# A change to a kernel

A Trainium2 kernel in raw Bass. Each change is traced through the code before it is run; then its result is given, and at the end why.

## The inputs

From the reference program:

~~~python
kernel_name = 'mk_decoder_postln_d1_seqx_r4_0fdf3f'
~~~

The reference program's inputs, by name, type and shape:

~~~text
x: float32 [8, 512, 256]
ctx_512: float32 [8, 1024, 128]
L0_attn_W_qkv: float32 [256, 3072]
L0_attn_RF: float32 [16, 64, 64]
L0_attn_W_out: float32 [1024, 256]
L0_attn_b_out: float32 [256]
L0_xattn_Wk: float32 [256, 256]
L0_xattn_bk: float32 [256]
L0_xattn_Wq: float32 [256, 256]
L0_xattn_bq: float32 [256]
L0_xattn_Wv: float32 [256, 256]
L0_xattn_bv: float32 [256]
L0_xattn_Wck: float32 [128, 256]
L0_xattn_bck: float32 [256]
L0_xattn_Wcq: float32 [256, 256]
L0_xattn_bcq: float32 [256]
L0_xattn_Wcv: float32 [128, 256]
L0_xattn_bcv: float32 [256]
L0_xattn_Wp: float32 [256, 256]
L0_xattn_bp: float32 [256]
L0_ffn_gate_w: float32 [8, 256]
L0_ffn_gate_b: float32 [8]
L0_ffn_w1: float32 [8, 1024, 256]
L0_ffn_b1: float32 [8, 1024]
L0_ffn_w2: float32 [8, 256, 1024]
L0_ffn_b2: float32 [8, 256]
~~~

## The kernel

This version passes the check below. Parts that the changes do not touch are left out, as marked.

~~~python
import numpy as np
import concourse.bass as bass
from concourse import mybir
from contextlib import ExitStack
F32 = mybir.dt.float32
F32R = mybir.dt.float32r
BF16 = mybir.dt.bfloat16
I32 = mybir.dt.int32
U32 = mybir.dt.uint32
ALU = mybir.AluOpType
ACT = mybir.ActivationFunctionType
AX = mybir.AxisListType
P = 128
B, T, C = 8, 512, 256
NT = T // P
KC = C // P
LH, LD = 16, 64
LR = LH * LD
NPAIR = LH // 2
QUAD = 32
NQ = P // QUAD
XH, XD = 16, 16
TC_, CC = 1024, 128
NTC = TC_ // P
E, HID = 8, 1024
# ... lines 26 to 28 left out
SCALE = float(1.0 / np.sqrt(XD))
NEG = -1e30
LOWEST = -3.0e38
HROW = 4 * XD
MROW = HROW // NT
ZW = 32
# ... lines 35 to 51 left out
JN = {name: n for n, (name, _, _, _) in enumerate(JOBS)}
WHO = {name: who for name, who, _, _ in JOBS}
SLOT = {name: slot for name, _, slot, _ in JOBS}
FORMER = {name: former for name, _, _, former in JOBS}
HALF = {"x1a": 0, "x1b": 1, "qc1": 0, "q1": 1, "proj0": 0, "proj1": 1}
ACT_AT = {name: sum(who in "AB" for _, who, _, _ in JOBS[:n + 1]) for name, n in JN.items()}
DVE_AT = {name: sum(who in "DB" for _, who, _, _ in JOBS[:n + 1]) for name, n in JN.items()}
N_ACT, N_DVE = ACT_AT["kf3"], DVE_AT["kf3"]
STAGED = {"kc0": (0, 0, ("qc1", "q1")), "kc1": (1, 0, ("q0", "k1")), "qc0": (0, 0, ("kc0",)), "q0": (1, 0, ("kc1",)),
# ... lines 61 to 63 left out
ST = {n: 16 * (2 if n[0] == "q" else 1) for n in STAGED}
HB = 2
PAIRS = XH // HB
SLOTS = 5
EARLY = 2
BANK = 512
NEARC, NEAR = 4 * 16, 8 * 16
CROSS_AT = {p: sum(16 if q == 0 else 32 for q in range(p % SLOTS, p + 1, SLOTS)) for p in range(PAIRS)}
SELF_AT = {p: sum(0 if q == 0 else 32 for q in range(p % SLOTS, p + 1, SLOTS)) for p in range(PAIRS)}
CROSS = [max(CROSS_AT[p] for p in range(i, PAIRS, SLOTS)) for i in range(SLOTS)]
SELF = [max(SELF_AT[p] for p in range(i, PAIRS, SLOTS)) for i in range(SLOTS)]
MAX_SELF = [[(3, 0)], [(2, 0), (0, 384)], [(1, 0)]]
EXP_SELF = [[(0, 0)], [(1, 0), (3, 384)], [(2, 0)]]
NSELF = len(EXP_SELF)
NU = NSELF + NTC
E_COLS = [512, 512, 256] + [BANK] * NTC
NMU = 2 * NT + len(MAX_SELF)
MBANKS = 3
# ... lines 82 to 88 stand in the diff
def head_half(j, a):
    half = a ^ SWAP[j % 4 // 2]
    return slice(half * LD, (half + 1) * LD)
FIRST_PARTS = [("v", 1, 3), ("qc1", 0, 3), ("q1", 0, 3), ("k1", 0, 3),
# ... lines 93 to 139 stand in the diff
def reciprocals_later():
    order = [e for e in ORDER if e[0] in ("max", "turn")]
    for p in range(PAIRS - 1):
        at = order.index(("turn", p, 0))
        order.insert(min(at + 1 + LATER, order.index(("turn", p + 1, 0))), order[at])
        del order[at]
    return order
DVE_ORDER = reciprocals_later()
RING = [e for e in ORDER if e[0] in ("max", "row", "turn")]
RING_AT = {e: n for n, e in enumerate(RING)}
NRING, NRED = len(RING), sum(e[0] == "max" for e in RING) + 1
LAST_TURN = ("turn", PAIRS - 1, 0)
RED_AT = {e: sum(f[0] == "max" or f == LAST_TURN for f in RING[:n + 1]) for n, e in enumerate(RING)}
NEXP = PAIRS * NU
TILE = 128
# ... lines 155 to 161 stand in the diff
BLANKS = 3
GROUP = 512 // TILE
assert NTILE * TILE >= B * T + E * (TILE - 1) - (TILE - 1)
def decoder(nc, x, xT, ctxT, wqkT, wv_l, rf, w_out, b_out, wk, bk, wq, bq, wv, bv, wck, bck, wcq, bcq,
            wcv, bcv, wp, bp, gate_wT, gate_b, w1T, b1p, w2T, b2, ident_d, mask_qk, mask_kq, sel_d, fold_d,
            tri_d, iota_d, number_d, out, nb=B):
    xs = nc.dram_tensor("xs", [NTILE, TILE, CR], F32, kind="Internal").ap()
    ctx = ExitStack()
    with ctx:
        ident = ctx.enter_context(nc.sbuf_tensor("ident", [P, P], F32))
        eid = ctx.enter_context(nc.sbuf_tensor("eid", [P, NTILE], I32))
        s_moved = ctx.enter_context(nc.semaphore("s_moved"))
        s_w2 = ctx.enter_context(nc.semaphore("s_w2"))
        s_w = [ctx.enter_context(nc.semaphore(f"s_w{i}")) for i in range(2)]
        b1s = [ctx.enter_context(nc.sbuf_tensor(f"b1s{i}", [P, NHC], F32)) for i in range(2)]
        with nc.sbuf_tensor("w2s", [P, E * NHC * C], F32) as w2s, \
                nc.sbuf_tensor("w1s0", [P, KC, HID], F32) as w1s0, nc.sbuf_tensor("w1s1", [P, KC, HID], F32) as w1s1:
            pass
# ... lines 180 to 184 left out
def attentions(nc, x, xT, ctxT, wqkT, wv_l, rf, w_out, b_out, wk, bk, wq, bq, wv, bv, wck, bck,
               wcq, bcq, wcv, bcv, wp, bp, gate_wT, gate_b, w2T, ident_d, mask_qk, mask_kq, sel_d, fold_d,
               tri_d, iota_d, number_d, ident, eid, w2s, w1s, b1s, w1T, b1p, s_moved, s_w2, s_w, xs, nb):
    scr_k = {name: nc.dram_tensor(f"scr_{name}", [PAIRS, HB, XD, 2, w], F32, kind="Internal").ap()
             for name, w in (("k", T), ("kc", TC_))}
    scr_q = {name: nc.dram_tensor(f"scr_{name}", [PAIRS, HB, XD, 2, 2, T], F32, kind="Internal").ap()
             for name in ("q", "qc")}
    ctx = ExitStack()
    with ctx:
        def sb(name, shape, dt=F32):
            return ctx.enter_context(nc.sbuf_tensor(name, shape, dt))
# ... lines 196 to 202 left out
        zt = sb("zt", [P, 2 * NT * HB, VW])
        sb("spare", [P, (NT - 1) * P - 2 * NT * HB * VW])
# ... lines 205 to 213 left out
        hk.append(sb("hk4", [P, T + TC_], F32R))
# ... lines 215 to 217 left out
        es = sb("es", [P, ERING, HB * BANK])
# ... lines 219 to 264 left out
        hq.append(sb("hq4", [P, 2 * T], F32R))
        craw = [sb(f"craw{i}", [P, NT, HB, 3]) for i in range(2)]
        minus = sb("minus", [P, 2], F32R)
        minus_f = sb("minus_f", [P, 2])
        inblock = sb("inblock", [P, NT])
        zk = sb("zk", [P, 2, T // 2])
        rec = sb("rec", [P, 2 * NT * HB])
        yn = sb("yn", [P, 2 * NT * HB, XD])
        y_s = sb("y_s", [P, NT, C])
        psum01 = y_s[:].rearrange("p i c -> p (i c)")
        psum23 = r_s[:].rearrange("p i c -> p (i c)")
        yT_s = g_s[:, :, 0:T]
        lg = sb("lg", [P, NT, E])
        lmax = sb("lmax", [P, NT])
        lw = sb("lw", [P, NT, E])
        tri = sb("tri", [P, P], BF16)
        ones = sb("ones", [P, P], BF16)
        onehot = sb("onehot", [P, NT, E], BF16)
# ... lines 283 to 295 stand in the diff
        used = sb("used", [P, 1])
        anew = sb("anew", [P, E])
        apart = sb("apart", [P, E])
        where = sb("where", [P, NT, E])
        slotf = sb("slotf", [P, NT])
        slot = sb("slot", [P, NT], U32)
        begun = kvh[:].rearrange("p j r -> p (j r)")[:, 0:NTILE * E].rearrange("p (t e) -> p t e", e=E)
        owner = sb("owner", [P, NTILE])
        newer = sb("newer", [P, NTILE])
        known = sb("known", [P, NTILE])
        ps = [ctx.enter_context(nc.psum_tensor(f"ps{i}", [P, 2 * BANK], F32)) for i in range(4)]
        eslot = [ps[2], ps[3]]
        mbank = [ps[0][:, 0:BANK], ps[0][:, BANK:2 * BANK], ps[1][:, 0:BANK]]
        zbank = ps[1][:, BANK:2 * BANK]
        s_const = sem("s_const")
        s_wqk = [sem(f"s_wqk{n}") for n in range(4)]
        s_zrf = sem("s_zrf")
        s_rf = sem("s_rf")
# ... lines 314 to 341 left out
        s_av = sem("s_av")
# ... lines 343 to 346 left out
        s_keep = sem("s_keep")
# ... lines 348 to 359 left out
        def cur(b, per, k):
            return b * per + (per + k)
# ... lines 362 to 367 left out
        NZ = NTILE * TILE // (P * BLANKS)
        assert NZ * P * BLANKS == NTILE * TILE
        @block.sync
        def _(sp):
# ... lines 372 to 393 left out
            const(iota[:], iota_d)
# ... lines 395 to 408 left out
            for n, src in enumerate((bk, bck, bq, bcq)):
                sp.dma_start(bias_c[:, n, :], src.rearrange("(k p) -> p k", p=P),
                             allow_slow_non_contiguous=True).then_inc(s_const, 16)
            for n, src in enumerate((bv, bcv)):
                sp.dma_start(bv_c[:, n, :], src.rearrange("(k p) -> p k", p=P),
                             allow_slow_non_contiguous=True).then_inc(s_const, 16)
            for dst, src in ((bo_bc, b_out), (bp_bc, bp), (gb_bc, gate_b)):
                const(dst[:], src.rearrange("(a c) -> a c", a=1).broadcast_to([P, dst.shape[1]]))
            sp.wait_ge(s_zsel, 1)
            for q in range(NQ):
                for dup in range(2):
                    for half in range(2):
                        row, head = q * QUAD + 4 * dup + 2 * half, 2 * (half * NQ + q)
                        sp.dma_start(sel_f[row:row + 2], sel_d[head:head + 2]).then_inc(s_sel, 16)
# ... lines 423 to 425 left out
            def near(name, done):
                stg, at, _ = STAGED[name]
                to = (hk if name[0] == "k" else hq)[0]
                col = T if name[:2] == "qc" else 0
                for n in range(2):
                    for dup in range(2):
                        row = 2 * n + dup if name[0] == "k" else 2 * dup + n
                        sp.dma_start(to[row:P:4, col:col + T].bitcast(F32), stage[0:HB * XD, stg, n, at:at + T].bitcast(F32)).then_inc(done, 16)
            def store(b, name, done=None):
                stg, at, _ = STAGED[name]
                if WHO[name] == "B":
                    sp.wait_ge(s_dve, cur(b, N_DVE, DVE_AT[name]))
                else:
                    sp.wait_ge(s_low, b * len(POOL_LOW) + (POOL_LOW.index(name) + 1))
# ... lines 440 to 443 left out
                if name[:-1] in scr_k:
                    to = scr_k[name[:-1]][half]
                    sp.dma_start(to.rearrange("p a r w t -> (p a r) w t"),
                                 stage[:, stg, :, at:at + to.shape[-1]].bitcast(F32)).then_inc(s_st[name], 16)
                else:
                    to = scr_q[name[:-1]][half]
                    for w in range(2):
                        sp.dma_start(to[:, :, :, w].rearrange("p a r d t -> (p a r) d t"),
                                     stage[:, stg, :, at:at + T].bitcast(F32)).then_inc(s_st[name], 16)
# ... lines 453 to 456 left out
            def free_slot(b, p):
                if p >= SLOTS:
                    sp.wait_ge(s_sc, cur(b, NEXP, (p - SLOTS + 1) * NU))
# ... lines 460 to 463 left out
            def load_keys(name, p, at, done):
                src = scr_k[name][p].rearrange("a r w t -> (a r w) t")
                rows, cols = src.shape
                sp.dma_start(hk[p % SLOTS][:, at:at + cols].bitcast(F32),
                             src.unsqueeze(1).broadcast_to([rows, 2, cols])).then_inc(done, 16)
            def load_queries(name, p, at, done):
                sp.dma_start(hq[p % SLOTS][:, at:at + T].bitcast(F32),
# ... lines 471 to 513 left out
            sp.wait_ge(s_av, NEXP * (nb + 1))
# ... lines 515 to 525 left out
        def _(pool):
            pool.sem_inc(s_xb, 2)
            pool.sem_inc(s_cut, PAIRS * NSELF)
            nc.gpsimd.iota(rowno[:], [[0, 1]], base=0, channel_multiplier=1).then_inc(s_rows, 1)
# ... lines 530 to 538 left out
            with pool.Fori(0, nb) as b:
# ... lines 540 to 551 left out
                for n, name in enumerate(POOL_LOW):
                    stg, at, _ = STAGED[name]
                    pool.wait_ge(s_act, cur(b, N_ACT, ACT_AT[name]))
                    nc.gpsimd.tensor_tensor(stage[:, stg, 1, at:at + T], whole[:, n, :],
                                            stage[:, stg, 0, at:at + T].bitcast(F32), ALU.subtract).then_inc(s_low, 1)
                def cut(p, n):
                    k = p * NU + n
                    pool.wait_ge(s_exp, cur(b, NEXP, k + 1))
                    pool.sem_inc(s_past, 1)
                    for j, col in EXP_SELF[n]:
                        block = es[:, k % ERING, :].rearrange("p (a c) -> p a c", a=HB)[:, :, col:col + P]
                        last = nc.gpsimd.affine_select(block, block, [[0, HB], [1, P]], ALU.is_ge, 0.0, base=0,
                                                       channel_multiplier=-1)
                    last.then_inc(s_cut, 1)
                def results(p):
                    pool.wait_ge(s_rec, b * (PAIRS - 1) + (p + 1))
                    pool.sem_inc(s_past, 1)
                    nc.gpsimd.tensor_tensor(yn[:], zt[:, :, 0:XD], rec[:].unsqueeze(2).broadcast_to([P, 2 * NT * HB, XD]),
                                            ALU.mult).then_inc(s_yn, 1)
                    pool.wait_ge(s_yn, b * (PAIRS - 1) + (p + 1))
                    pool.sem_inc(s_past, 1)
                    rows = sums_of()
                    nc.gpsimd.tensor_tensor(y_s[:, :, p * HB * XD:(p + 1) * HB * XD], rows[:, 0], rows[:, 1],
                                            ALU.add).then_inc(s_ys, 1)
                for kind, p, n in ORDER:
                    if kind == "exp" and n < NSELF:
                        cut(p, n)
                    elif kind == "turn" and p < PAIRS - 1:
# ... lines 580 to 584 left out
                for i in range(NT):
                    nc.gpsimd.indirect_dma_start(
                        xs_rows, bass.IndirectOffsetOnAxis(slot[:, i:i + 1], 0), x1[:, i, :], None,
                        bounds_check=NTILE * TILE - 1).then_inc(s_moved, 16)
# ... lines 589 to 591 left out
        def _(pe):
            mm, tr = nc.tensor.matmul, nc.tensor.transpose
            pe.sem_inc(s_ring, NRING)
            pe.sem_inc(s_sc, NEXP)
            pe.sem_inc(s_av, NEXP)
# ... lines 597 to 627 left out
            def ring_slot(b, entry):
                n = RING_AT[entry]
                if n >= MBANKS:
                    kind, p, _ = former = RING[n - MBANKS]
                    if kind == "row":
                        pe.wait_ge(s_mrow, cur(b, PAIRS, p + 1))
                    elif kind == "turn" and former != LAST_TURN:
# ... lines 635 to 638 left out
            def max_unit(b, p, m):
                n, a = divmod(m, HB)
# ... lines 641 to 650 left out
                pb, at = ring_slot(b, ("max", p, m)), slice(a * HROW, (a + 1) * HROW)
                if n >= 2 * NT:
                    for t, col in MAX_SELF[n - 2 * NT]:
                        w = (t + 1) * P
                        last = mm(pb[:, col:col + w], hq[i][at, t * P:(t + 1) * P], hk[i][at, 0:w], start=True, stop=True)
                else:
                    t, half = divmod(n, 2)
                    last = mm(pb, hq[i][at, T + t * P:T + (t + 1) * P],
                              hk[i][at, T + half * BANK:T + (half + 1) * BANK], start=True, stop=True)
                last.then_inc(s_ring, 1)
            def maxima_rows(b, p):
                pb = ring_slot(b, ("row", p, 0))
                pe.wait_ge(s_max, cur(b, PAIRS, p + 1))
                tr(pb[:, 0:P], mpad[:], ident[:]).then_inc(s_ring, 1)
            def exp_scores(b, p, n):
                i, k = p % SLOTS, p * NU + n
# ... lines 667 to 670 left out
                pe.wait_ge(s_exp, cur(b, NEXP, k - 1))
                pb = [eslot[k % 2][:, a * BANK:(a + 1) * BANK] for a in range(HB)]
                rows = [slice(a * HROW, (a + 1) * HROW) for a in range(HB)]
                w = int(n >= NSELF)
                neg = [minus[at, w:w + 1].broadcast_to([HROW, P]) for at in rows]
                turned = range(HB - 1, -1, -1)
                if n < NSELF:
                    for j, col in EXP_SELF[n]:
                        w = T - j * P
                        for a in turned:
                            mm(pb[a][:, col:col + w], hk[i][rows[a], j * P:(j + 1) * P], hq[i][rows[a], j * P:T],
                               start=True, stop=False)
                        for a in turned:
                            last = mm(pb[a][:, col:col + w], neg[a], mrow[p % 2][rows[a], j * P:T], start=False, stop=True)
                else:
                    j = n - NSELF
                    for a in turned:
                        mm(pb[a], hk[i][rows[a], T + j * P:T + (j + 1) * P], hq[i][rows[a], T:2 * T], start=True, stop=False)
                    for a in turned:
                        last = mm(pb[a], neg[a], mrow[p % 2][rows[a], :], start=False, stop=True)
                last.then_inc(s_sc, 1)
            def weigh(b, p, n):
# ... lines 693 to 699 stand in the diff
                else:
                    pe.wait_ge(s_exp, cur(b, NEXP, p * NU + n + 1))
                z = zbank[:, 0:T // 2] if own else zbank[:, T // 2:T]
                for j, col in (EXP_SELF[n] if own else [(n - NSELF, 0)]):
                    first = j if own else 0
                    for f in range(2):
                        tiles = [t for t in (f, f + 2) if t >= first]
                        if not tiles:
                            continue
                        for a in range(HB):
                            at = a * BANK + col + (tiles[0] - first) * P
                            weights = e[:, at:at + P] if len(tiles) == 1 else \
                                e[:, a * BANK + col:a * BANK + col + T].rearrange("p (c f t) -> p c f t", c=2, f=2)[:, :, f, :] \
                                if first == 0 else e[:, at:at + 3 * P].rearrange("p (c t) -> p c t", c=3)[:, 0:3:2, :]
                            row = (f * HB + a) * ZW
                            last = mm(z[row:row + VW, (2 - len(tiles)) * P:2 * P], (va if own else vca)[:, j, p * HB + a, :], weights,
                                      start=n in (0, NSELF), stop=n in (NSELF - 1, NU - 1))
# ... lines 717 to 723 stand in the diff
                        last = tr(pb[:, col:col + P], zk[:, w, c * P:(c + 1) * P], ident[:])
                last.then_inc(s_ring, 1)
            def qfeat(i):
                def fill(t, halves=(0, 1)):
                    for a in halves:
                        j = 2 * i + a
                        for c in range(KC):
                            last = mm(t[:, a * T:(a + 1) * T], wqf[:, c, j * P:(j + 1) * P],
                                      xT_s[:, c, :], start=c == 0, stop=c == KC - 1)
                    return last
                return fill
            def kfeat(i):
                def fill(t, halves=(0, 1)):
                    for half in halves:
                        for c in range(KC):
                            last = mm(t[:, half * 512:(half + 1) * 512], xT_s[:, c, i * P:(i + 1) * P],
                                      wkf[:, c, half * 512:(half + 1) * 512], start=c == 0, stop=c == KC - 1)
                    return last
# ... lines 742 to 752 left out
            for c in range(KC):
                last = mm(ps[0][:, 0:C], bv_c[:, 0, c:c + 1].broadcast_to([P, P]), wp_s[:, c, :], start=c == 0, stop=c == KC - 1)
# ... lines 755 to 757 left out
            with pe.Fori(0, nb) as b:
# ... lines 759 to 792 left out
                def kvprod(t):
                    for j in range(NPAIR):
                        for c in range(KC):
                            for a in range(2):
                                at, own = head_half(j, a), slice(j * P + a * LD, j * P + (a + 1) * LD)
                                last = mm(t[at, j * LD:(j + 1) * LD], wvl[:, c, own], g_s[:, c, own],
# ... lines 799 to 807 left out
                def mprod(k):
                    def fill(t):
                        for first in range(2):
                            for s in range(2):
                                n = 2 * s + first
                                for a in range(2):
                                    at, j = head_half(4 * k + n, a), 4 * k + n
                                    last = mm(t[a * LD:(a + 1) * LD, n * C:(n + 1) * C], kvh[at, j, :], wo[at, j, :],
# ... lines 816 to 883 left out
                def rows(src, w, tiles=range(NT)):
                    def fill(t):
                        for n, i in enumerate(tiles):
# ... lines 887 to 902 left out
                for kind, p, n in ORDER:
                    if kind == "max":
                        max_unit(b, p, n)
                    elif kind == "row":
                        maxima_rows(b, p)
                    elif kind == "exp":
                        exp_scores(b, p, n)
                    elif kind == "weigh":
                        weigh(b, p, n)
                    elif kind == "turn":
                        turn_results(b, p)
                    elif p == "v":
                        part(b, p, n, values)
                    elif p in ("qc1", "q1", "k1"):
                        job(b, p, proj({"qc1": wcq_s, "q1": wq_s, "k1": wk_s}[p], 1))
                    elif p == "qf0" and n == 0:
                        pe.wait_ge(s_x, (b + 2) * 32)
                        part(b, p, n, qfeat(0))
                    elif kind == "part":
# ... lines 922 to 925 left out
                job(b, "proj0", rows(yT_s, wp_s, (0, 1)), act="yT")
                job(b, "proj1", rows(yT_s, wp_s, (2, 3)))
# ... lines 928 to 934 left out
                    for i in range(NT):
                        for c in range(KC):
                            last = mm(t[:, i * E:(i + 1) * E], x1T[:, c, i * P:(i + 1) * P], gw_s[:, c, :],
                                      start=c == 0, stop=c == KC - 1)
                    return last
                job(b, "gate", gate, act="x2T")
                part(b, "kf2", 1, kfeat(2))
                def rank(t):
                    mm(t[:, 0:NT * E], tri[:], onehot[:].rearrange("p i e -> p (i e)"), start=True, stop=False)
                    for i in range(NT - 1):
                        mm(t[:, (i + 1) * E:NT * E], ones[:], onehot[:, i].unsqueeze(1).broadcast_to([P, NT - 1 - i, E]),
                           start=False, stop=i == NT - 2)
                    for i in range(NT):
                        last = mm(t[:, NT * E:(NT + 1) * E], ones[:], onehot[:, i], start=i == 0, stop=i == NT - 1)
                    return last
                job(b, "rank", rank, dve="gate")
                job(b, "kf3", kfeat(3))
        @block.scalar
# ... lines 953 to 959 stand in the diff
            def relu_k(i, t):
                return nc.scalar.activation(phik[:, i, :], t[:], ACT.Relu)
            for n in range(2 * NQF):
                act.wait_ge(s_early, n + 1)
                (relu_q(n, ps[n]) if n < NQF else relu_k(n - NQF, ps[n - NQF])).then_inc(s_relu, 1)
            act.wait_ge(s_relu, 2 * NQF)
            act.sem_inc(s_act, N_ACT)
            with act.Fori(0, nb) as b:
                def full(name):
                    act.wait_ge(s_tile, cur(b, NJ, JN[name] + 1))
                    if name in HALF:
                        return ps[SLOT[name]][:, HALF[name] * BANK:(HALF[name] + 1) * BANK]
                    return ps[SLOT[name]]
                t = full("g0")
                nc.scalar.activation(g_s[:, 0, :], t[:], ACT.Copy).then_inc(s_act, 1)
                def high_part(name, bias_n, m, w, last=True):
                    stg, at, before = STAGED[name]
                    t = full(name)
                    for n in before:
                        act.wait_ge(s_st[n], cur(b, ST[n], 0 if n in LAST_STAGED else ST[n]))
                    high = nc.scalar.activation(stage[:, stg, 0, at:at + w], t[:, 0:w], ACT.Identity,
# ... lines 981 to 984 left out
                nc.scalar.activation(g_s[:, 1, :], t[:], ACT.Copy).then_inc(s_act, 1)
# ... lines 986 to 988 left out
                nc.scalar.activation(kvh[:], t[:, 0:NPAIR * LD].rearrange("p (j r) -> p j r", j=NPAIR),
                                     ACT.Copy).then_inc(s_act, 1)
                for k in range(2):
                    t = full(f"m{k}")
                    nc.scalar.activation(m_s[:, 4 * k:4 * k + 4, :], t[:].rearrange("p (a c) -> p a c", a=4),
                                         ACT.Copy).then_inc(s_act, 1)
                for k in range(2):
                    t = full(f"vc{k}")
                    nc.scalar.activation(vca[:, 4 * k:4 * k + 4, :, 0:XD], t[:].rearrange("p (a h d) -> p a h d", a=4, h=XH),
                                         ACT.Copy).then_inc(s_act, 1)
                high_part("kc1", 1, 1, TC_)
                nc.scalar.activation(x1T[:, 0, :], full("x1a"), ACT.Copy).then_inc(s_act, 1)
# ... lines 1001 to 1003 left out
                def whole_part(name, bias_n):
                    t = full(name)
                    high_part(name, bias_n, 1, T, last=False)
                    nc.scalar.activation(whole[:, POOL_LOW.index(name), :], t[:, 0:T], ACT.Identity,
                                         bias=bias_c[:, bias_n, 1:2]).then_inc(s_act, 1)
                def values():
                    nc.scalar.activation(va[:, :, :, 0:XD], full("v")[:].rearrange("p (i h d) -> p i h d", i=NT, h=XH),
                                         ACT.Copy).then_inc(s_act, 1)
                def maxima_rows(p):
                    n = RING_AT["row", p, 0]
                    act.wait_ge(s_ring, cur(b, NRING, n + 1))
                    if p >= 2:
                        act.wait_ge(s_sc, cur(b, NEXP, (p - 1) * NU))
                    for t in range(NT):
                        last = nc.scalar.activation(mrow[p % 2][:, t * P:(t + 1) * P], mbank[n % MBANKS][:, 0:P],
                                                    ACT.Copy, scale=inblock[:, t:t + 1])
                    last.then_inc(s_mrow, 1)
                def exp_unit(p, n):
                    w, k = E_COLS[n], p * NU + n
                    act.wait_ge(s_sc, cur(b, NEXP, k + 1))
                    act.wait_ge(s_av, cur(b, NEXP, k + 1 - ERING))
# ... lines 1025 to 1035 stand in the diff
                    act.wait_ge(s_ys, cur(b, PAIRS, p))
                    tv = mbank[s % MBANKS].rearrange("p (n d) -> p n d", d=ZW)
                    nc.scalar.activation(zt[:], tv[:, :, 0:VW], ACT.Copy).then_inc(s_zt, 1)
                for kind, p, n in ORDER:
                    if kind == "row":
                        maxima_rows(p)
                    elif kind == "turn" and p < PAIRS - 1:
                        turned(p)
# ... lines 1044 to 1050 stand in the diff
                        act.wait_ge(s_nearc, (b + 1) * NEARC)
                        whole_part("qc1", 3)
                    elif p == "q1":
                        act.wait_ge(s_near, (b + 1) * NEAR)
                        whole_part("q1", 2)
                    elif p == "k1":
                        whole_part("k1", 0)
                    elif kind == "part" and n == 1:
                        relu_q(int(p[-1]), full(p)).then_inc(s_act, 1)
                t = full("yT")
                nc.scalar.activation(yT_s, t[:].rearrange("p (c t) -> p c t", c=KC), ACT.Copy).then_inc(s_act, 1)
                relu_q(3, full("qf3")).then_inc(s_act, 1)
                for n in LAST_STAGED:
                    act.wait_ge(s_st[n], cur(b, ST[n], ST[n]))
                for i in range(2):
                    relu_k(i, full(f"kf{i}")).then_inc(s_act, 1)
                t = full("x2T")
                nc.scalar.activation(x1T[:], t[:].rearrange("p (c t) -> p c t", c=KC), ACT.Copy).then_inc(s_act, 1)
# ... lines 1069 to 1071 left out
        def _(dve):
            v = nc.vector
            steps = [0]
# ... lines 1075 to 1088 left out
            v.memset(place[:], 0.0)
            v.memset(room[:], 0.0)
            v.memset(used[:], 0.0)
            v.memset(owner[:], 0.0)
            for e in range(E):
                v.memset(rank8[:, e:e + 1], float(E - e))
            v.memset(zk[:], 0.0).then_inc(s_setup, 1)
            dve.wait_ge(s_setup, 1)
            for n in range(BLANKS):
                last = v.memset(blank[:, n * CR + C:(n + 1) * CR], NOBODY)
            last.then_inc(s_setup, 1)
            for n, w in enumerate((wqf, wkf)):
                for c in range(KC):
                    dve.wait_ge(s_wprod, 2 * n + c + 1)
                    last = v.tensor_copy(w[:, c, :], ps[2 * n + c][:])
            last.then_inc(s_setup, 1)
            dve.wait_ge(s_const, 16 * LOADS)
            v.tensor_copy(causal[:, (NT - 1) * P:NT * P], r_s[:, 0, 0:P])
# ... lines 1107 to 1113 stand in the diff
            v.reduce_sum(inblock[:], ident[:].rearrange("p (a t c) -> p t a c", a=HB, t=NT), AX.XY)
            v.tensor_tensor(bv_c[:, 0, :], bv_c[:, 0, :], bv_c[:, 1, :], ALU.add).then_inc(s_fold, 1)
            dve.wait_ge(s_sel, 16 * SEL_DMA)
            v.tensor_copy(sel[:], sel_f).then_inc(s_setup, 1)
            dve.wait_ge(s_rows, 1)
            v.tensor_scalar(rowin[:], rowno[:], QUAD - 1, None, ALU.bitwise_and).then_inc(s_rows, 1)
            dve.wait_ge(s_rows, 2)
            v.tensor_scalar(minus[:], minus_f[:], -1.0, None, ALU.mult)
            v.tensor_scalar(lowrow[:], rowin[:], 4.0, -1.0, ALU.is_ge, ALU.mult).then_inc(s_rows, 1)
            dve.wait_ge(s_rows, 3)
            dve.wait_ge(s_early, 2 * NQF + 1)
            v.tensor_tensor(bp_bc[:], ps[0][:, 0:C], bp_bc[:], ALU.add).then_inc(s_fold, 1)
            dve.wait_ge(s_fold, 2)
            dve.sem_inc(s_dve, N_DVE)
            def other_sums(psums):
                v.tensor_tensor(psum23, phik[:, 2, :], phik[:, 3, :], ALU.add).then_inc(s_psum, 1)
                dve.wait_ge(s_psum, psums)
                v.tensor_tensor(psum01, psum01, psum23, ALU.add).then_inc(s_psum, 1)
            dve.wait_ge(s_relu, 2 * NQF)
            other_sums(2)
            with dve.Fori(0, nb) as b:
                def step(ins):
                    steps[0] += 1
                    ins.then_inc(s_dstep, 1)
                    dve.wait_ge(s_dstep, b * NSTEP + steps[0])
# ... lines 1139 to 1155 left out
                v.scalar_tensor_tensor(rT[:], rhi[:].bitcast(F32), lowrow[:, 0:1], den[:], ALU.mult, ALU.add).then_inc(s_dve, 1)
                def low_part(name, bias_n, m, w):
                    stg, at, _ = STAGED[name]
                    t = full(name)
                    dve.wait_ge(s_act, cur(b, N_ACT, ACT_AT[name]))
                    for c in range(0, w, 512):
                        last = v.scalar_tensor_tensor(stage[:, stg, 1, at + c:at + c + 512], t[:, c:c + 512],
                                                      bias_c[:, bias_n, m:m + 1],
                                                      stage[:, stg, 0, at + c:at + c + 512].bitcast(F32), ALU.add, ALU.subtract)
                    last.then_inc(s_dve, 1)
                for k in range(4):
# ... lines 1167 to 1169 left out
                    v.tensor_tensor(phiq[:, 2 * k:2 * k + 2, :], phiq[:, 2 * k:2 * k + 2, :],
                                    t[:].rearrange("p (a t) -> p a t", a=2), ALU.mult).then_inc(s_dve, 1)
# ... lines 1172 to 1194 left out
                def reduce(p, m):
                    s = RING_AT["max", p, m]
                    n, a = divmod(m, HB)
# ... lines 1198 to 1205 left out
                    else:
                        t, half = divmod(n, 2)
                        last = v.reduce_max(craw[p % 2][:, t, a:a + 1, 1 + half], pb, AX.X)
                    last.then_inc(s_red, 1)
                    if m == MAXES - 1:
                        dve.wait_ge(s_red, cur(b, NRED, RED_AT["max", p, m]))
                        if p:
                            dve.wait_ge(s_ring, cur(b, NRING, RING_AT["row", p - 1, 0] + 1))
                        rows = mpad[:].rearrange("p (a t c) -> p t a c", a=HB, t=NT)
                        v.tensor_tensor(rows[:, :, :, 0:2], craw[p % 2][:, :, :, 0:2], craw[p % 2][:, :, :, 0:3:2],
# ... lines 1216 to 1219 left out
                def last_results():
# ... lines 1221 to 1226 left out
                    v.tensor_tensor(yn[:], tv[:, :, 0:XD], rec[:].unsqueeze(2).broadcast_to([P, 2 * NT * HB, XD]),
                                    ALU.mult).then_inc(s_red, 1)
                    dve.wait_ge(s_red, cur(b, NRED, RED_AT["turn", p, 0]))
                    rows = sums_of()
                    v.tensor_tensor(y_s[:, :, p * HB * XD:(p + 1) * HB * XD], rows[:, 0], rows[:, 1], ALU.add).then_inc(s_ys, 1)
                    dve.wait_ge(s_ys, cur(b, PAIRS, p + 1))
                for kind, p, n in DVE_ORDER:
                    if kind == "max":
                        reduce(p, n)
                    elif kind == "turn" and p == PAIRS - 1:
                        last_results()
                    elif kind == "turn":
                        reciprocals(p)
                dve.wait_ge(s_xb, cur(b, 2, 2))
                residual("proj0", 0)
                residual("proj1", 1)
                layer_norm()
                t = full("gate")
                step(v.tensor_tensor(lg[:], t[:, 0:NT * E].rearrange("p (i e) -> p i e", i=NT),
                                     gb_bc[:].unsqueeze(1).broadcast_to([P, NT, E]), ALU.add))
                step(v.reduce_max(lmax[:], lg[:], AX.X))
                step(v.tensor_tensor(lw[:], lg[:], lmax[:].unsqueeze(2).broadcast_to([P, NT, E]), ALU.is_ge))
                step(v.tensor_tensor(lw[:], lw[:], rank8[:].unsqueeze(1).broadcast_to([P, NT, E]), ALU.mult))
                step(v.reduce_max(lmax[:], lw[:], AX.X))
                v.tensor_tensor(onehot[:], lw[:], lmax[:].unsqueeze(2).broadcast_to([P, NT, E]),
                                ALU.is_equal).then_inc(s_dve, 1)
                t = full("rank")
                v.tensor_copy(ranked[:], t[:, 0:(NT + 1) * E]).then_inc(s_dve, 1)
                dve.wait_ge(s_dve, cur(b, N_DVE, DVE_AT["rank"]))
                within, total = ranked[:, 0:NT * E].rearrange("p (i e) -> p i e", i=NT), ranked[:, NT * E:(NT + 1) * E]
# ... lines 1257 to 1264 stand in the diff
                step(v.tensor_scalar(first[:], first[:], used[:, 0:1], None, ALU.add))
                step(v.scalar_tensor_tensor(anew[:], first[:, 0:E], float(TILE), room[:], ALU.mult, ALU.subtract))
                step(v.tensor_tensor(apart[:], place[:], anew[:], ALU.subtract))
                step(v.tensor_tensor(where[:], within, by_tile(room), ALU.is_lt))
                step(v.tensor_tensor(where[:], where[:], by_tile(apart), ALU.mult))
                step(v.tensor_tensor(where[:], where[:], by_tile(anew), ALU.add))
                step(v.tensor_tensor(where[:], where[:], within, ALU.add))
                step(v.tensor_tensor(where[:], where[:], onehot[:], ALU.mult))
                step(v.reduce_sum(slotf[:], where[:], AX.X))
                v.tensor_copy(slot[:], slotf[:]).then_inc(s_route, 1)
                step(v.tensor_tensor(begun, upto[:].unsqueeze(2).broadcast_to([P, NTILE, E]),
                                     first[:, 0:E].unsqueeze(1).broadcast_to([P, NTILE, E]), ALU.is_ge))
                v.tensor_scalar(known[:], upto[:], used[:, 0:1], None, ALU.is_lt)
                step(v.reduce_sum(newer[:], begun, AX.X))
                step(v.tensor_tensor(owner[:], owner[:], newer[:], ALU.subtract))
                step(v.tensor_tensor(owner[:], owner[:], known[:], ALU.mult))
                step(v.tensor_tensor(owner[:], owner[:], newer[:], ALU.add))
                v.tensor_scalar(eid[:], owner[:], 1.0, None, ALU.subtract).then_inc(s_eid, 1)
                step(v.scalar_tensor_tensor(apart[:], over[:], 0.0, apart[:], ALU.is_le, ALU.mult))
                step(v.tensor_tensor(place[:], apart[:], anew[:], ALU.add))
                v.scalar_tensor_tensor(room[:], fresh[:], float(TILE), over[:], ALU.mult, ALU.subtract)
# ... lines 1286 to 1289 left out
            assert steps[0] == NSTEP, steps[0]
def layer_norm_steps(v, step, src, dst, stats, mv, nwt, nwi, done, n=NT):
# ... lines 1292 to 1294 left out
    v.tensor_scalar(mv[:, 0, :], mv[:, 0, :], 0.5, None, ALU.mult)
    v.tensor_scalar(mv[:, 1, :], mv[:, 1, :], 1.0 / C, LN_EPS, ALU.mult, ALU.add)
    step(v.scalar_tensor_tensor(mv[:, 3, :], mv[:, 2, :], 0.25, mv[:, 2, :], ALU.mult, ALU.mult))
# ... lines 1298 to 1300 left out
    step(v.tensor_scalar(nwi[:, 1, :], nwi[:, 0, :], -1.0, float(0x5F3759DF), ALU.mult, ALU.add))
    y0 = nwi[:, 1, :].bitcast(F32)
    for k in range(3):
        a, t2, y1 = nwt[:, 1, :], nwt[:, 2, :], nwt[:, 3 + k % 2, :]
        step(v.scalar_tensor_tensor(a, y0, -0.5, y0, ALU.mult, ALU.mult))
        step(v.tensor_tensor(t2, a, ve, ALU.mult))
        step(v.scalar_tensor_tensor(y1, t2, 1.5, y0, ALU.add, ALU.mult))
        y0 = y1
    for i in range(n):
        last = v.tensor_scalar(dst[:, i, :], src[:, i, :], mv[:, 0, i:i + 1], y0[:, i:i + 1],
                               ALU.subtract, ALU.mult)
# ... lines 1312 to 1317 left out
def experts(nc, ident, eid, w2s, w1s, b1s, s_moved, s_w2, s_w, xs, w1T, b1p, b2, out):
    ctx = ExitStack()
    with ctx:
        def sb(name, shape, dt=F32):
            return ctx.enter_context(nc.sbuf_tensor(name, shape, dt))
# ... lines 1323 to 1330 left out
        xinT = [sb(f"xinT{i}", [P, KC, TILE]) for i in range(2)]
        hT = [sb(f"hT{i}", [P, NHC, TILE]) for i in range(2)]
# ... lines 1333 to 1340 left out
        py = [ctx.enter_context(nc.psum_tensor(f"py{i}", [P, TH, 512], F32)) for i in range(2)]
# ... lines 1342 to 1360 left out
        def _(sp):
# ... lines 1362 to 1365 left out
            sp.dma_start(b2s[:], b2.rearrange("e c -> (e c)").unsqueeze(0).broadcast_to([P, E * C])).then_inc(s_b2, 16)
# ... lines 1367 to 1381 left out
        def _(pool):
# ... lines 1383 to 1386 left out
            def begin(t, i, landed, former=None):
# ... lines 1388 to 1390 left out
                nc.gpsimd.tensor_tensor(base[i][:], xin[i][:, :, 0:C],
                                        b2s[:, bass.ds(e * C, C)].unsqueeze(1).broadcast_to([P, TH, C]), ALU.add)
# ... lines 1393 to 1420 left out
        def _(pe):
# ... lines 1422 to 1424 left out
            def turn(i):
                for k in range(KC):
                    for n in range(TH):
                        last = tr(px[:, k * TILE + n * P:k * TILE + (n + 1) * P], xin[i][:, n, k * P:(k + 1) * P], ident[:])
# ... lines 1429 to 1432 left out
            def tile(tt, i, more=True):
# ... lines 1434 to 1436 left out
                for c in range(NH2):
                    g = i * NH2 + c
                    pe.wait_ge(s_ha, tt * (2 * NH2) + (2 * NH2 + g - 1))
                    for a in range(GROUP):
                        for k in range(KC):
                            last = mm(ph[g % 2][:, a * TILE:(a + 1) * TILE],
# ... lines 1443 to 1445 left out
                if more:
# ... lines 1447 to 1461 left out
        def _(act):
            act.sem_inc(s_ha, 2 * NH2)
            def copy_turned(i):
                nc.scalar.activation(xinT[i][:], px[:, 0:KC * TILE].rearrange("p (k t) -> p k t", k=KC), ACT.Copy).then_inc(s_xc, 1)
            act.wait_ge(s_xt, 1)
            copy_turned(0)
            def tile(tt, i, more=True):
                for c in range(NH2):
                    g = i * NH2 + c
                    act.wait_ge(s_h, tt * (2 * NH2) + (2 * NH2 + g + 1))
                    for a in range(GROUP):
                        last = nc.scalar.activation(hT[i][:, GROUP * c + a, :], ph[g % 2][:, a * TILE:(a + 1) * TILE],
                                                    ACT.Relu, bias=b1s[i][:, GROUP * c + a:GROUP * c + a + 1])
                    last.then_inc(s_ha, 1)
                if more:
# ... lines 1477 to 1483 left out
        def _(dve):
            v = nc.vector
            steps = [0]
            dve.sem_inc(s_yr, 2)
            def tile(tt, i):
                def tile_step(ins):
                    steps[0] += 1
                    ins.then_inc(s_step, 1)
                    dve.wait_ge(s_step, tt * E_STEPS + steps[0])
# ... lines 1493 to 1505 left out
            assert steps[0] == E_STEPS, steps[0]
            steps[0] = 0
            tile(NTILE // 2, 0)
_ORDER = ("x xT ctxT wqkT wv_l rf w_out b_out wk bk wq bq wv bv wck bck wcq bcq wcv bcv wp bp "
          "gate_wT gate_b w1T b1p w2T b2 ident mask_qk mask_kq sel fold tri iota number").split()
def kernel(**inputs):
# ... lines 1512 to 1527 left out
    at = np.arange(P)
    a["ident"] = np.eye(P, dtype=np.float32)
    a["mask_qk"] = np.where(at[None, :] <= at[:, None], 0, NEG).astype(np.float32)
    a["mask_kq"] = np.where(at[:, None] <= at[None, :], 0, NEG).astype(np.float32)
# ... lines 1532 to 1538 left out
    a["tri"] = (at[:, None] < at[None, :]).astype(np.float32)
    a["iota"] = np.ascontiguousarray(np.broadcast_to(np.arange(B * NT, dtype=np.float32), (P, B * NT)))
    a["number"] = a["iota"] * P + at[:, None].astype(np.float32)
    nc = _bacc.Bacc("TRN2", target_bir_lowering=False, num_devices=1)
    arrays, args = {}, []
    for name in _ORDER:
        arrays[f"in_{name}"] = c(a[name])
        args.append(nc.dram_tensor(f"in_{name}", a[name].shape, mybir.dt.from_np(a[name].dtype), kind="ExternalInput").ap())
    args.append(nc.dram_tensor("out_0", (B, T, C), F32, kind="ExternalOutput").ap())
# ... lines 1548 to 1550 left out
~~~

## The check

Each version is built for the chip and then run in the instruction-level simulator with its race detector on. The run must end, and the outputs must be finite and agree with the reference within bounds. A version can fail by a data race, a semaphore race, a deadlock, NaN or inf, wrong values, a read of memory that it has not written, or a refusal by the build. The simulator fills memory that was never written with NaN and refuses most reads of bytes that still belong to an earlier tile. The race detector takes semaphore waits and drains, with what follows from them, as order. Queue order serves between TensorE's matmuls and transposes, except in the row-tile case below; on another engine it does not order a compute instruction's write after an earlier compute instruction's read, whatever the distance. It also counts as data races, when nothing orders them, two engines on one PSUM bank and 32-partition quadrant, reads included; two matmuls from different row tiles of one tiling mode into one bank and quadrant; and two Pool instructions in which different Q7 cores both read or both write the same 16 partitions, the cores being counted from each operand's start partition. A wait on an engine's compute instruction covers its earlier compute instructions. Most reads of SBUF or PSUM bytes last written under another tensor's name are refused, padding included.

## Change 1, to the kernel above

~~~diff
--- before.py
+++ after.py
@@ -82,7 +82,9 @@
 MAXES = NMU * HB
 ERING = 4
 AHEAD = 8
-ROW_AFTER = (4, 6)
+ROW_AFTER = 4
+MORE, MORE_CYCLES = 2, 2
+CYCLE = 3
 BEHIND = 4
 LATER = 2
 SWAP = (0, 1)
@@ -93,47 +95,37 @@
                ("qf0", 0, 4), ("qf0", 1, 4), ("qf1", 0, 4), ("qf1", 1, 4)]
 PARTS = {"v": 2, "qf0": 2, "qf1": 2, "qf2": 2, "qf3": 2, "kf2": 2}
 def heads_order():
-    maxima = []
-    for p in range(PAIRS):
-        maxima += [("max", p, m) for m in range(MAXES)]
-    for p in range(PAIRS):
-        at = maxima.index(("max", p, MAXES - 1)) + 1 + (ROW_AFTER[p % 2] if p + 1 < PAIRS else 0)
-        maxima.insert(at, ("row", p, 0))
+    maxima = [("max", p, m) for p in range(PAIRS) for m in range(MAXES)]
+    order, rows, turns = [], list(range(PAIRS)), []
     def take(count):
-        taken = []
-        while maxima and (count or maxima[0][0] == "row"):
-            count -= maxima[0][0] == "max"
-            taken.append(maxima.pop(0))
-        return taken
-    order = []
+        order.extend(maxima[:count])
+        del maxima[:count]
+    def row_if_due(behind):
+        p = rows[0] if rows else None
+        if rows and (PAIRS - p - 1) * MAXES - behind >= len(maxima):
+            order.append(("row", rows.pop(0), 0))
     for name, part, count in FIRST_PARTS:
-        order += take(count)
+        take(count)
         order.append(("part", name, part))
-    order += take(MAXES + AHEAD - sum(count for _, _, count in FIRST_PARTS))
-    turns, late = [], []
+    take(MAXES + ROW_AFTER - sum(count for _, _, count in FIRST_PARTS))
+    row_if_due(ROW_AFTER)
+    take(AHEAD - ROW_AFTER)
     steps = PAIRS * NU
-    for k in range(0, steps + BEHIND, 2):
-        weighed = late + [m for m in (k - BEHIND, k - BEHIND + 1) if m >= 0]
-        late = []
+    for k in range(0, steps + BEHIND, CYCLE):
         if turns:
             order.append(turns.pop())
-        for m in weighed:
-            if m % NU == 0 and m and order[-1] == ("keep", m // NU - 1, 0):
-                late.append(m)
-                continue
+        for m in range(max(0, k - BEHIND), min(steps, k - BEHIND + CYCLE)):
             order.append(("weigh", *divmod(m, NU)))
-            if m % NU == NU - 1:
+            if m % NU == NSELF - 1:
                 order.append(("keep", m // NU, 0))
+            elif m % NU == NU - 1:
+                order.append(("keep", m // NU, 1))
                 turns.append(("turn", m // NU, 0))
-        order += take(1)
-        if k < steps:
-            order.append(("exp", *divmod(k, NU)))
-        order += take(HB)
-        if k + 1 < steps:
-            order.append(("exp", *divmod(k + 1, NU)))
-        order += take(1)
-        order += [("weigh", *divmod(m, NU)) for m in late]
-        late = []
+        take(1)
+        for n in range(k, min(steps, k + CYCLE)):
+            order.append(("exp", *divmod(n, NU)))
+            take(HB if n + 1 < k + CYCLE else 1 + (MORE if k < MORE_CYCLES * CYCLE else 0))
+        row_if_due(min(ROW_AFTER, len(maxima)) if maxima else 0)
     assert not maxima
     return order + [("part", "qf2", 0)] + turns + [("part", "qf2", 1)]
 ORDER = heads_order()
@@ -155,7 +147,7 @@
 TH = TILE // P
 NTILE = (B * T + E * (TILE - 1)) // TILE
 assert NTILE % 2 == 1
-MORE = T // TILE
+MORE_TILES = T // TILE
 CR = C + 1
 E_STEPS = 30
 NOBODY = float(1 << 20)
@@ -283,13 +275,13 @@
         iota = sb("iota", [P, B * NT])
         number = sb("number", [P, B * NT])
         upto = sb("upto", [P, NTILE])
-        full_at = sb("full_at", [P, MORE])
+        full_at = sb("full_at", [P, MORE_TILES])
         below = sb("below", [P, E + 1, E])
         ranked = sb("ranked", [P, (NT + 1) * E])
         place = sb("place", [P, E])
         room = sb("room", [P, E])
         over = sb("over", [P, E])
-        more = sb("more", [P, E, MORE])
+        more = sb("more", [P, E, MORE_TILES])
         fresh = sb("fresh", [P, E])
         prior = sb("prior", [P, E + 1, E])
         first = sb("first", [P, E + 1])
@@ -693,7 +685,9 @@
                 if p == 0 and n == 0:
                     pe.wait_ge(s_vone, b + 1)
                 if n == 0:
-                    pe.wait_ge(s_keep, cur(b, PAIRS, p))
+                    pe.wait_ge(s_keep, cur(b, 2 * PAIRS, 2 * p - 1))
+                if n == NSELF:
+                    pe.wait_ge(s_keep, cur(b, 2 * PAIRS, 2 * p))
                 e, own = es[:, (p * NU + n) % ERING], n < NSELF
                 if own:
                     pe.wait_ge(s_cut, cur(b, PAIRS * NSELF, p * NSELF + n + 1))
@@ -717,7 +711,7 @@
                 last.then_inc(s_av, 1)
             def turn_results(b, p):
                 pb = ring_slot(b, ("turn", p, 0))
-                pe.wait_ge(s_keep, cur(b, PAIRS, p + 1))
+                pe.wait_ge(s_keep, cur(b, 2 * PAIRS, 2 * p + 2))
                 for w in range(2):
                     for c in range(2):
                         col = (w * 2 + c) * P
@@ -953,7 +947,7 @@
         def _(act):
             act.sem_inc(s_mrow, PAIRS)
             act.sem_inc(s_exp, NEXP)
-            act.sem_inc(s_keep, PAIRS)
+            act.sem_inc(s_keep, 2 * PAIRS)
             act.sem_inc(s_zt, PAIRS - 1)
             def relu_q(i, t):
                 return nc.scalar.activation(phiq[:, 2 * i:2 * i + 2, :], t[:].rearrange("p (a t) -> p a t", a=2), ACT.Relu)
@@ -1025,11 +1019,11 @@
                     nc.scalar.activation(es[:, k % ERING, :].rearrange("p (a c) -> p a c", a=HB)[:, :, 0:w],
                                          eslot[k % 2][:].rearrange("p (a c) -> p a c", a=HB)[:, :, 0:w],
                                          ACT.Exp, scale=SCALE).then_inc(s_exp, 1)
-                def keep(p):
-                    act.wait_ge(s_av, cur(b, NEXP, (p + 1) * NU))
-                    if p:
+                def keep(p, w):
+                    act.wait_ge(s_av, cur(b, NEXP, p * NU + (NU if w else NSELF)))
+                    if p and w == 0:
                         act.wait_ge(s_ring, cur(b, NRING, RING_AT["turn", p - 1, 0] + 1))
-                    nc.scalar.activation(zk[:].rearrange("p w t -> p (w t)"), zbank, ACT.Copy).then_inc(s_keep, 1)
+                    nc.scalar.activation(zk[:, w, :], zbank[:, w * (T // 2):(w + 1) * (T // 2)], ACT.Copy).then_inc(s_keep, 1)
                 def turned(p):
                     s = RING_AT["turn", p, 0]
                     act.wait_ge(s_ring, cur(b, NRING, s + 1))
@@ -1044,7 +1038,7 @@
                     elif kind == "exp":
                         exp_unit(p, n)
                     elif kind == "keep":
-                        keep(p)
+                        keep(p, n)
                     elif p == "v":
                         values()
                     elif p == "qc1":
@@ -1107,7 +1101,7 @@
             v.tensor_copy(tri[:], y_s[:, 0, 0:P])
             v.tensor_copy(upto[:, 0:B * NT], iota[:])
             v.tensor_scalar(upto[:, B * NT:NTILE], iota[:, 0:NTILE - B * NT], float(B * NT), None, ALU.add)
-            v.tensor_scalar(full_at[:], iota[:, 0:MORE], float(TILE), None, ALU.mult)
+            v.tensor_scalar(full_at[:], iota[:, 0:MORE_TILES], float(TILE), None, ALU.mult)
             v.tensor_tensor(below[:], iota[:, 0:E + 1].unsqueeze(2).broadcast_to([P, E + 1, E]),
                             iota[:, 0:E].unsqueeze(1).broadcast_to([P, E + 1, E]), ALU.is_gt)
             v.reduce_sum(minus_f[:], ident[:].rearrange("p (b c) -> p c b", c=MROW)[:, 0:2, :], AX.X)
@@ -1257,8 +1251,8 @@
                 def by_tile(of):
                     return of[:].unsqueeze(1).broadcast_to([P, NT, E])
                 step(v.tensor_tensor(over[:], total, room[:], ALU.subtract))
-                step(v.tensor_tensor(more[:], over[:].unsqueeze(2).broadcast_to([P, E, MORE]),
-                                     full_at[:].unsqueeze(1).broadcast_to([P, E, MORE]), ALU.is_gt))
+                step(v.tensor_tensor(more[:], over[:].unsqueeze(2).broadcast_to([P, E, MORE_TILES]),
+                                     full_at[:].unsqueeze(1).broadcast_to([P, E, MORE_TILES]), ALU.is_gt))
                 step(v.reduce_sum(fresh[:], more[:], AX.X))
                 step(v.tensor_tensor(prior[:], below[:], fresh[:].unsqueeze(1).broadcast_to([P, E + 1, E]), ALU.mult))
                 step(v.reduce_sum(first[:], prior[:], AX.X))
~~~

### Trace

1. Hunks in order.
   - Constants: `ROW_AFTER` becomes 4; `MORE, MORE_CYCLES = 2, 2` and `CYCLE = 3` are new.
   - `heads_order` is rewritten. It produces `ORDER`, followed by PE, ACT, Pool and (as `DVE_ORDER`) DVE, and it sets `RING_AT` and `RED_AT`.
   - The tile constant `MORE` becomes `MORE_TILES`; `full_at` and `more` follow.
   - `weigh` waits on `s_keep` at n == 0 (2p-1) and at n == NSELF (2p).
   - `turn_results` waits for 2p+2, and `s_keep` is primed with 2*PAIRS.
   - `keep(p, w)` copies half of `zbank` into `zk[:, w, :]`; its caller passes n.
   - The `full_at` and `more` operations take the new name.

2. The rename. `MORE_TILES = T // TILE` = 512 // 128 = 4, as before. The other `MORE` = 2 is used only inside `heads_order`. Every printed use in the routing has the new name, shapes [P, 4] and [P, 8, 4]. This closes.

3. `s_keep` arithmetic. `cur(b, per, k)` is b*per + per + k, per = 16. The prime is 16, and each pair adds 2. At b = 0, p = 0, n == 0 the wait is for 15 and passes; n == NSELF waits for 16 and passes. For p = 1 the waits are 17 (keep(0,0)) and 18 (keep(0,1)). The turn of p = 7 waits for 32, which is all sixteen keeps. Next trip n == 0 waits for 31. The counts agree.

4. Is a PSUM bank shared between a keep and a weigh? `zbank` is `ps[1][:, BANK:2 * BANK]`, one 2 KiB bank. keep(0,0) reads columns 0:256 on all partitions after weigh(0,2). weigh(0,3) writes columns 256:512 of the same bank in rows starting at 0, 32, 64 and 96. Its waits are `s_keep` 16 (the prime) and `s_exp` for exp 3, which was queued before the keep. In the cycle k = 6 the weighs are m = 2, 3, 4, so no exp_scores stands between weighs 2 and 3. Nothing orders ACT's read against PE's write. The Trainium skill's PSUM page states that a collision goes by bank and 32-partition quadrant, disjoint columns included. So this is a race if execution gets there. Whether it does depends on the order, run next.

5. `heads_order` by hand. NT = 4 and len(MAX_SELF) = 3, so NMU = 11, MAXES = 22, and `maxima` has 8 * 22 = 176 entries. `FIRST_PARTS` is v 3, qc1 3, q1 3, k1 3, then qf0 4, 4 and qf1 4, 4. The sum is 12 + 16 = 28. After that loop 148 maxima remain.
   Next comes `take(MAXES + ROW_AFTER - sum(...))` = 22 + 4 - 28 = -2. Is a negative count harmless? The old `take` was called there with 22 + 8 - 28 = 2, and it was a counting loop. The new one is `order.extend(maxima[:count])` and `del maxima[:count]`. With count -2 the slice is everything but the last two: 146 entries go into the order, and 2 remain.

6. What follows in the order. `row_if_due(4)`: p = 0, (8-0-1)*22 - 4 = 150 >= 2, so ("row", 0, 0) is appended, after 174 maxima reaching into pair 7. `take(4)` takes the last 2. In the cycles `take` finds an empty list, and each cycle appends one row. `assert not maxima` holds, so the build is not stopped there. Rows 1 to 7 land at the ends of cycles k = 0 to 18. RING is therefore max 0..173, row 0 at index 174, then the last two maxima and the rest. `RING_AT["row", 0, 0]` = 174.

7. DVE on this order, b = 0. `reduce(0, 21)` is ring entry 21; p = 0, so there is no ring wait for a former row and it builds `mpad` for pair 0. DVE goes on to pair 1. `reduce(1, 21)` is entry 43. After its `s_red` increment it meets
   `if p: dve.wait_ge(s_ring, cur(b, NRING, RING_AT["row", p - 1, 0] + 1))`, which is NRING + 175. PE increments `s_ring` once per ring entry, after a prime of NRING. DVE thus stands until PE has finished 175 entries, row 0 among them.

8. PE on this order. `ring_slot` for entry n >= 3 waits for the consumer of entry n-3, since there are three banks. The "row" branch is printed as a wait on `s_mrow`; the branch for maxima falls in left-out lines, but `RED_AT` counts exactly the reductions that `s_red` carries. Entry 46 reuses entry 43's bank, whose reduction has completed. Entry 47 reuses the bank of entry 44, which is max (2, 0); its reduction comes after DVE's wait in step 7. PE stops at entry 47 while DVE needs entry 174. Each waits for the other.

9. Could another path reach row 0 even if the left-out bank wait were different? Pair 5 uses slot 0 again. `free_slot` has SP wait for `s_sc` of (5 - 5 + 1) * 11 = 11 exponent units of pair 0. In PE's stream those come after every maximum of pairs 5 to 7. The wait in `max_unit` for the loaded operands is left out, but the reload itself cannot precede exp 0. That is a second circular dependence by the same cause.

10. Could another instruction satisfy DVE's wait? The printed PE increments of `s_ring` are the prime, `max_unit`, `maxima_rows` and `turn_results`; all follow RING order. PE has no exp or weigh before row 0, so nothing from those units lets it skip. The stall holds on every schedule.

11. Weighing. The bank race of step 4 is real in the code, but it lies in cycle k = 6, past a row 0 that PE never issues. The deadlock comes first and is certain: the order puts nearly all maxima ahead of row 0, while DVE's pair 1 requires row 0. The forecast is that the build completes and the run stops with PE at about ring entry 47 and DVE waiting for entry 174.

Verdict before the run: it deadlocks (chance of passing: 2 in 100).

### Result

The version deadlocked.

~~~text
DeadlockException: Deadlock detected!
simulate(): machine quiescent with 12 timeline(s) still parked — deadlock:
  Core 0: PE waits for DVE, DVE waits for PE.
  The program has branches, so an instruction said to be still to come may never run.
  Core 0: PE is stuck at I-1185 (Matmult, kernel.py:650): s_red (Sem149) is 221 and must be >= 222. DVE I-4207 (TensorReduce, kernel.py:1202) adds 1 on each pass of its loop, and DVE is stuck in that loop at I-4408; 176 more instructions would add to it.
  Core 0: DVE is stuck at I-4408 (TensorTensor, kernel.py:1209): s_ring (Sem148) is 239 and must be >= 367. PE I-951 (Matmult, kernel.py:650) adds 1 on each pass of its loop, and PE is stuck in that loop at I-1185; 191 more instructions would add to it.
  Core 0: ACT is stuck at I-3303 (Activation, kernel.py:1012): s_ri
~~~

## Trying a fix

Steps 5 to 8 found it: s_red 221 of 222 is PE at ring entry 47; s_ring 239 of 367 is DVE wanting row 0. The ACT line is cut. Row 0 must follow 28 maxima, with no negative take. Step 4's zbank race at both s_keep waits is mended too.

~~~diff
--- before.py
+++ after.py
@@ -107,8 +107,7 @@
     for name, part, count in FIRST_PARTS:
         take(count)
+        row_if_due(ROW_AFTER)
         order.append(("part", name, part))
-    take(MAXES + ROW_AFTER - sum(count for _, _, count in FIRST_PARTS))
-    row_if_due(ROW_AFTER)
-    take(AHEAD - ROW_AFTER)
+    take(MAXES + AHEAD - sum(count for _, _, count in FIRST_PARTS))
     steps = PAIRS * NU
     for k in range(0, steps + BEHIND, CYCLE):
@@ -686,7 +685,7 @@
                     pe.wait_ge(s_vone, b + 1)
                 if n == 0:
-                    pe.wait_ge(s_keep, cur(b, 2 * PAIRS, 2 * p - 1))
+                    pe.wait_ge(s_keep, cur(b, 2 * PAIRS, 2 * p))
                 if n == NSELF:
-                    pe.wait_ge(s_keep, cur(b, 2 * PAIRS, 2 * p))
+                    pe.wait_ge(s_keep, cur(b, 2 * PAIRS, 2 * p + 1))
                 e, own = es[:, (p * NU + n) % ERING], n < NSELF
                 if own:
~~~

Row 0 follows maximum 28, and 30 maxima precede the cycles; rows 1 to 7 then end cycles 2, 5, 9, 13, 16, 20 and 23, each before its pair's first exp. Both s_keep waits now cover the last read of zbank, and each awaited keep stands earlier in ORDER, so no circle arises. The likely remaining risk is a left-out wait that assumed the former order of parts, rows and turns. That weighs little. Chance of passing: 84 in 100.

The patched version passed the check.

The run confirms the patch as a whole, off the chip; neither hunk ran alone, so the bank race and its cure rest on the code. Both faults are cured. "Row 0 must follow 28 maxima" is false: it must follow pair 0's 22 and stand no later than ring entry 46, three after pair 1's last maximum; a last `FIRST_PARTS` count of 2 would give 26. The second hunk gives up the overlap of a `keep` with the next `weigh` where the weighs before and after it fall in one cycle.

## Why change 1 failed

A pair's row has to come, in ring order, no later than three entries after the next pair's last maximum, behind whose reduction DVE waits for it, if only maxima stand between. That follows from the three-bank ring and the `s_ring` wait in `reduce`. Before the change the rows stood inside `maxima`, and `take` counted down from 2.

`zbank` had one `keep` per pair, and the next pair's first `weigh` waited for it. Two keeps need two such waits, since collisions go by bank and quadrant.

A chip would hang too (not run): the semaphore waits themselves form the cycle, and the Trainium skill's page on hangs lists unsatisfiable waits as a cause.

The trace in hindsight. The forecast was right. Step 5 decided it by evaluating -2 as a slice bound; steps 7 and 8 then name the exact stalls. Step 8's bank wait rested on left-out lines, and the message settles it: PE waits on `s_red`. Step 9 rested partly on the left-out operand waits in `max_unit`, and the run stopped before testing it.

Step 4's bank race was never reached in the failing run. Step 3 found that the counts agree, but agreeing counts do not show that they name the right keep: 2p - 1 at n == 0 also left out `keep(p - 1, 1)`, the last reader of `zbank`. When both weighs fall in one cycle, as for p = 2 (m = 21 and 22), no exp_scores stands between them. The patched version waits for 2p and 2p + 1.

To carry over. When a schedule generator's counting loop becomes a slice, evaluate each count with the real constants: a negative one takes nearly everything. Then check that PE can still reach every row while DVE stands waiting for it: the ring lets PE go at most three entries past the last one consumed. When one copy out of a PSUM bank is split in two, make the next write to the bank wait for the latest copy that reads the same quadrants, whichever columns it reads.
